# A change to a kernel

A Trainium2 kernel in raw Bass. Each change is traced through the code before it is run; then its result is given, and at the end why.

## The inputs

From the reference program:

~~~python
kernel_name = 'mk_decoder_postln_d1_seqx_r8_6ca796'
~~~

The reference program's inputs, by name, type and shape:

~~~text
x: float32 [32, 128, 128]
ctx_1024: float32 [32, 128, 128]
mask_BxS2_bf0: bool [32, 128]
L0_attn_wq: float32 [128, 128]
L0_attn_wk: float32 [128, 128]
L0_attn_wv: float32 [128, 128]
L0_attn_wo: float32 [128, 128]
L0_xattn_Wq: float32 [128, 128]
L0_xattn_bq: float32 [128]
L0_xattn_Wk: float32 [128, 128]
L0_xattn_bk: float32 [128]
L0_xattn_Wv: float32 [128, 128]
L0_xattn_bv: float32 [128]
L0_ffn_Wr: float32 [8, 128]
L0_ffn_br: float32 [8]
L0_ffn_W1: float32 [8, 512, 128]
L0_ffn_b1: float32 [8, 512]
L0_ffn_W2: float32 [8, 128, 512]
L0_ffn_b2: float32 [8, 128]
L0_ffn_gamma: float32 [128]
L0_ffn_beta: float32 [128]
~~~

## The kernel

This version passes the check below. Parts that the changes do not touch are left out, as marked.

~~~python
from contextlib import ExitStack
import concourse.bass as bass
from concourse import mybir
def decoder_layer(nc, x, ctx_1024, mask, wq, wk, wv, wo, Wq, bq, Wk, bk, Wv, bv,
                  Wr, br, W1, b1, W2, b2, gamma, beta, out):
    F32, BF16, F16 = mybir.dt.float32, mybir.dt.bfloat16, mybir.dt.float16
    U8, U32, I32 = mybir.dt.uint8, mybir.dt.uint32, mybir.dt.int32
    ALU, ACT, AX = mybir.AluOpType, mybir.ActivationFunctionType, mybir.AxisListType
    B, P, D = x.shape
    H, HD = 16, D // 16
    E, F = W1.shape[0], W1.shape[1]
    FC = F // P
    TB = 4
    T = B // TB
    NT = TB * P
    HS = 64
    HR = P // HS
    HG = H // HR
    X_SCALE = 8.0
    NEG = -1e30
# ... lines 21 to 37 stand in the diff
    with ctx:
        def sb(name, shape, dt=F32):
            return ctx.enter_context(nc.sbuf_tensor(name, shape, dt))
# ... lines 41 to 55 left out
            def settle(self):
                self.eng.wait_ge(self.s, self.n + self.turn)
        X = sb("X", [P, B + TB, D])
# ... lines 59 to 101 left out
        ones = sb("ones", [P, P])
# ... lines 103 to 112 left out
        PS = ctx.enter_context(nc.psum_tensor("PS", [P, 8, 512], F32))
# ... lines 114 to 136 left out
        consts = ctx.enter_context(nc.semaphore("consts"))
        route_consts = ctx.enter_context(nc.semaphore("route_consts"))
# ... lines 139 to 164 left out
        TC = D + H
# ... lines 166 to 286 left out
        w_first = sb("w_first", [P, TB])
        oh = sb("oh", [P, 2, TB, E])
# ... lines 289 to 310 stand in the diff
        unused_ids = sb("unused_ids", [P, NU, 2], I32)
        pad = sb("pad", [P, PR, RW])
# ... lines 313 to 315 left out
        xs = nc.dram_tensor("xs", [E * B * P + U, RW], F32, kind="Internal").ap()
        ys = nc.dram_tensor("ys", [2 * B * P + NU * U, D], F32, kind="Internal").ap()
# ... lines 318 to 324 left out
        ou = [floats[:, first + 2 * D * n:first + 2 * D * (n + 1)].rearrange("p (s d) -> p s d", s=2)
              for first in (0, 1280) for n in range(OD // 2)]
        xuT = [halves[:, 1536 + 2 * U * n:1536 + 2 * U * (n + 1)].rearrange("p (a t) -> p a t", a=2) for n in range(2)]
        h_hi, h_lo = ([halves[:, 4096 + FC * U * n:4096 + FC * U * (n + 1)].rearrange("p (c t) -> p c t", c=FC)
                       for n in part] for part in ((0, 1), (2, 3)))
        rows2 = W2_raw[:].rearrange("p a b -> p (a b)")
        zb = [rows2[:, NT * n:NT * (n + 1)].rearrange("p (i d) -> p i d", i=TB) for n in range(4)]
        yb = [rows2[:, NT * n:NT * (n + 1)].rearrange("p (i d) -> p i d", i=TB) for n in range(4, 8)]
# ... lines 333 to 357 left out
        run_ready = ctx.enter_context(nc.semaphore("run_ready"))
# ... lines 359 to 362 left out
        count_psum = ctx.enter_context(nc.semaphore("count_psum"))
        count_read = ctx.enter_context(nc.semaphore("count_read"))
# ... lines 365 to 374 left out
        sent = [ctx.enter_context(nc.semaphore(f"sent{n}")) for n in range(OD)]
# ... lines 376 to 398 left out
        def turns(eng, lag, slot, chain=None, steps=0):
# ... lines 400 to 402 left out
            with eng.Fori(0, (T - lag) // 2) as pair:
                if chain:
                    first = chain.n
# ... lines 406 to 409 left out
            if chain:
                made = chain.n - first
# ... lines 412 to 414 left out
        def slots(j, side, first, end, by=1):
            return QK[:, j, side, :, 0:6 * HD].rearrange("p h (s d) -> p h s d", d=HD)[:, :, first:end:by, :]
# ... lines 417 to 430 left out
            return 0 <= u - 3 < T - 1
        def sent_by(eng, j):
# ... lines 433 to 442 stand in the diff
        block = ctx.enter_context(nc.Block())
        def bcast_dma(eng, dst, src, s):
            eng.dma_start(dst, src.rearrange("(a n) -> a n", a=1).broadcast_to((P, src.shape[0]))).then_inc(s, 16)
        @block.sync
        def _(sp):
# ... lines 448 to 451 left out
            sp.dma_start(X[:, 0:TB, :], x[0:TB].rearrange("b s d -> s b d")).then_inc(x0_in, 16)
            sp.dma_start(X[:, TB:2 * TB, :], x[TB:2 * TB].rearrange("b s d -> s b d")).then_inc(x1_in, 16)
            sp.dma_start(W1_raw[:], W1.rearrange("e (c p) d -> p (e c) d", p=P)).then_inc(w1_in, 16)
            sp.dma_start(X[:, 2 * TB:B, :], x[2 * TB:B].rearrange("b s d -> s b d")).then_inc(x_in, 16)
# ... lines 456 to 468 left out
            def a_slot(u, parity, there, j):
                l, i = divmod(j - 4, TB)
# ... lines 471 to 487 left out
            def load_unit(j):
# ... lines 489 to 491 left out
                row = sp.value_load(unit_tab[0:1, 0, j:j + 1], min_val=0, max_val=UNUSED)
                sp.dma_start(xu[j % XD], xs[bass.ds(row, U), :].rearrange("(s p) r -> p s r", p=P)).then_inc(unit_in[j % XD], 16)
            def load_rows(t):
                n = t % 4
                if t >= 4:
                    sp.wait_ge(stored[n], 16)
                for a, buffer in enumerate((zb[n], yb[n])):
                    first = B * P * a + NT * t
                    sp.dma_start(buffer, ys[first:first + NT, :].rearrange("(b p) d -> p b d", p=P)
                                 ).then_inc(yrow_in[n], 16)
# ... lines 502 to 508 stand in the diff
                load_unit(j)
            for t in range(T - 2, T):
                posted_by(sp, t)
# ... lines 512 to 530 stand in the diff
                sp.wait_ge(stored[n], 16 * 2)
        @block.gpsimd
        def _(pool):
# ... lines 534 to 536 left out
            pool.memset(round_up[:], ROUND)
            pool.memset(round_down[:], -ROUND).then_inc(consts, 1)
            ch(pool.memset(sel[:], 1.0))
            pool.memset(ones[:], 1.0).then_inc(consts, 1)
            pool.memset(half[:], -0.5).then_inc(consts, 1)
            ch.settle()
            for m in (ident, ident16):
                pool.affine_select(out=m[:], in_=m[:], compare_op=ALU.not_equal, fill=1.0, base=0,
                                   pattern=[[-1, P]], channel_multiplier=1).then_inc(consts, 1)
            pool.iota(eiota[:], pattern=[[0, TB], [1, E]], base=0, channel_multiplier=0,
                      allow_small_or_imprecise_dtypes=True).then_inc(consts, 1)
            ch(pool.memset(diag[:], 0.0))
            ch.settle()
            for part in range(3):
                ch(pool.affine_select(out=diag[:, part, :], in_=diag[:, part, :], compare_op=ALU.not_equal,
                                      fill=1.0, base=-E * part, pattern=[[-1, E]], channel_multiplier=1))
            ch.settle()
            ch(pool.tensor_tensor(diag_sum[:], diag[:, 0, :], diag[:, 1, :], ALU.add))
            ch.settle()
            ch(pool.tensor_tensor(diag_sum[:], diag_sum[:], diag[:, 2, :], ALU.add))
# ... lines 557 to 561 left out
            pool.memset(X[:, B:B + TB, :], 0.0)
# ... lines 563 to 568 left out
            pool.affine_select(out=minus_ident[:], in_=minus_ident[:], compare_op=ALU.not_equal, fill=-1.0, base=0,
                               pattern=[[-1, P]], channel_multiplier=1).then_inc(consts, 1)
            ch(pool.memset(pad[:], 0.0))
# ... lines 572 to 580 stand in the diff
            pool.iota(pad[:, :, D].bitcast(I32), pattern=[[0, PR]], base=2 ** 20, channel_multiplier=0
                      ).then_inc(pad_ready, 1)
            pool.affine_select(out=tri16[:], in_=tri16[:], compare_op=ALU.is_gt, fill=0.0, base=0,
                               pattern=[[1, P]], channel_multiplier=-1).then_inc(route_consts, 1)
            pool.affine_select(out=identh[:], in_=identh[:], compare_op=ALU.not_equal, fill=1.0, base=0,
                               pattern=[[-1, P]], channel_multiplier=1).then_inc(route_consts, 1)
# ... lines 587 to 593 stand in the diff
            def invert_rms(n, first, end):
                pool.wait_ge(x_ms, n)
                pool.tensor_tensor(rms1[:, first:end], ssq1[:, first:end], half[:, first:end], ALU.pow).then_inc(x_rms, 1)
# ... lines 597 to 611 left out
            def y_rows(t):
# ... lines 613 to 615 left out
                ch(pool.tensor_tensor(f2[:], inv2[:], w_mean[:, 3:4].broadcast_to((P, TB)), ALU.mult))
                pool.tensor_tensor(rs2[:], rms2[:], s2[:], ALU.mult).then_inc(rs2_ready, 1)
            def first_scales(t):
                after(pool, mv1_ready, t + 1)
                after(pool, x1_ready, t)
                ch(pool.tensor_tensor(ve1[:], mv1[:, :, 1], norm_eps[:], ALU.add))
# ... lines 622 to 627 left out
            def weigh(u, j):
                k, i = TB * u + j, (j - 2) % TB
                after(pool, e1_ready, k - 1)
                rows = prod2[:, i % 2, :].rearrange("p (t c) -> p t c", c=TC)
                a = rows[:, :, D:TC].unsqueeze(2)
                v = v1[:, i, :].rearrange("p (t d a) -> p t d a", a=1, t=H)
                pool.tensor_tensor(rows[:, :, 0:D].rearrange("p t (d h) -> p t d h", d=HD),
                                   a.broadcast_to((P, H, HD, H)), v.broadcast_to((P, H, HD, H)), ALU.mult
# ... lines 636 to 669 left out
            def number_rows(t):
# ... lines 671 to 674 left out
                ch(pool.iota(staged[:, t % 2, :, :, D].bitcast(I32), pattern=[[P, TB], [B * P, 2]], base=NT * t,
                             channel_multiplier=1))
# ... lines 677 to 680 left out
            def post_rows(t, i, a):
                pool.indirect_dma_start(xs[:], bass.IndirectOffsetOnAxis(ap=spot_u[:, t % 2, a, i:i + 1], axis=0),
                                        staged[:, t % 2, i, a, :], None).then_inc(posted[t % 2], 16)
            def b_slot(u, parity, there, j):
# ... lines 685 to 695 left out
                if there(-l):
# ... lines 697 to 709 left out
                    for side, low in enumerate((5, 2)):
                        last = pool.tensor_tensor(slots(i, side, low, low + 1)[:, :, 0, :], heads(qk_rest[:, side]),
                                                  slots(i, side, 1, 2)[:, :, 0, :], ALU.subtract)
# ... lines 713 to 731 left out
            def send(j):
                pool.wait_ge(ids_ready, j + 1)
                pool.wait_ge(ou_ready, j + 1)
                for s in range(2):
                    pool.indirect_dma_start(ys[:], bass.IndirectOffsetOnAxis(ap=ids[:, j % KD, s:s + 1].bitcast(U32), axis=0),
                                            ou[j % OD][:, s, :], None).then_inc(sent[j % OD], 16)
# ... lines 738 to 740 left out
            def add_beta(t):
                pool.wait_ge(y_summed, t + 1)
                pool.tensor_tensor(X[:, TB * t:TB * t + TB, :], X[:, TB * t:TB * t + TB, :],
                                   bet[:].unsqueeze(1).broadcast_to((P, TB, D)), ALU.add).then_inc(x2_beta, 1)
            def center(t):
                invert(t, ve3, rstd3, ve3_ready, rstd3_ready)
                add_beta(t)
            def finish(t):
                invert(t, ve4, rstd4, ve4_ready, rstd4_ready)
            invert_roots(T + 1)
            number_rows(T - 2)
            for i in range(TB):
                for a in range(2):
# ... lines 754 to 767 stand in the diff
            finish(4)
            center(7)
            finish(5)
            finish(6)
            finish(7)
        @block.tensor
        def _(pe):
            pe.wait_ge(consts, 7)
            pe.wait_ge(w_sums_ready, 1)
            pe.matmul(PS[:, 0, 0:4], ones[:], w_abs[:], start=True, stop=True).then_inc(first_psum, 1)
# ... lines 778 to 781 left out
            def expert(g):
# ... lines 783 to 788 left out
                for n in range(4):
                    c = 4 * g + n
                    pe.matmul(PS[:, banks[0], n * P:(n + 1) * P], W1_raw[:, c, :], ident[:], start=True, stop=False)
                    pe.matmul(PS[:, banks[0], n * P:(n + 1) * P], w_last[:, c:c + 1].broadcast_to((P, P)), minus_ident[:],
# ... lines 793 to 866 left out
            def turn_tile(t):
                after(pe, x2_ready, t + 1)
                need(pe, rank_read, t)
                for i in range(TB):
                    last = pe.transpose(PS[:, 6, i * P:(i + 1) * P], X[:, TB * t + i, :], ident[:])
# ... lines 872 to 881 left out
            def rank(t):
                pe.wait_ge(pick_ready, t + 1)
                need(pe, run_ready, t)
                ranks = PS[:, 6, 0:TB * E].rearrange("p (a e) -> p a e", a=TB)
# ... lines 886 to 896 stand in the diff
                after(pe, x1_ready, u + 1)
                after(pe, qT_ready, TB * u - 1)
                for i in range(TB):
                    last = pe.transpose(PS[:, 4, i * P:(i + 1) * P], X[:, TB * u + i, :], ident[:])
# ... lines 901 to 909 left out
            def b_slot(u, parity, there, j):
# ... lines 911 to 916 left out
                def half_scores(a, left, right, used, ready):
                    for g in range(HG // 2):
                        for r in range(HR):
                            rows = slice(HS * r, HS * r + used)
                            last = pe.matmul(PS[:, 2 * a + r, g * P:(g + 1) * P], left[rows, HG // 2 * a + g, :],
                                             right[rows, HG // 2 * a + g, :], start=True, stop=True)
                    last.then_inc(ready, 1)
                def route_step(j):
# ... lines 925 to 927 left out
                    if j == 0:
                        turn_tile(u - 3)
                    elif j == 1:
                        score_experts(u - 3)
                    elif j == 3:
                        rank(u - 3)
                k = TB * u + j - 1
                l, i = divmod(j - 3, TB)
                if there(-l):
                    after(pe, qT_ready, k - 1)
# ... lines 938 to 944 left out
                l, i = divmod(j - 1, TB)
                if there(-l):
# ... lines 947 to 954 left out
                        pe.wait_ge(xT_ready, u - 2)
                    if route_turn(u) and j == 2:
# ... lines 957 to 964 stand in the diff
                if there(-((j - 7) // TB)):
                    after(pe, outT_ready, k - 5)
# ... lines 967 to 970 left out
                l, i = divmod(j - 4, TB)
# ... lines 972 to 976 left out
                l, i = divmod(j - 2, TB)
# ... lines 978 to 981 left out
                def half_outputs(a):
                    l, i = divmod(j - 6, TB)
# ... lines 984 to 994 left out
                def half_shifted(a):
                    l, i = divmod(j - 5, TB)
                    if there(-l):
                        after(pe, qmT_ready, k - 3)
                        after(pe, max_done, 2 * (k - 2) + a + 1 if there(-((j - 3) // TB)) else 2 * B)
                        after(pe, p_ready, 2 * (k - 5) + a + 1)
# ... lines 1001 to 1009 stand in the diff
                    after(pe, qmT_ready, k - 2)
                    spread(4, i, 0, qT_psum)
# ... lines 1012 to 1023 left out
            pe.matmul(PS[:, 7, 0:2], ones[0:2, :], w_top_diag[:], start=True, stop=True).then_inc(w_top_spread, 1)
# ... lines 1025 to 1046 left out
            def turn_over(j):
                pe.wait_ge(unit_in[j % XD], 16 * (j // XD + 1))
                need(pe, xuT_ready, j)
                rows = xu[j % XD].bitcast(F16)
                turned = PS[:, 7, 0:U].bitcast(F16).rearrange("p (a s t) -> p a s t", a=2, s=2)
                for part in range(2):
                    for s in range(2):
                        last = pe.transpose(turned[:, part, s, :], rows[:, s, part * D:(part + 1) * D], identh[:])
                last.then_inc(t_psum, 1)
            def up(j, e):
# ... lines 1057 to 1059 left out
                for c in range(FC):
                    h = PS[:, 2 * (j % 2) + c // 2, (c % 2) * U:(c % 2 + 1) * U]
# ... lines 1062 to 1082 left out
            def route_last(n):
                if n == 0:
                    turn_tile(T - 1)
                elif n == 1:
                    score_experts(T - 1)
                elif n == 2:
# ... lines 1089 to 1095 stand in the diff
            owner_of = {}
            for j in range(NU):
                if j == NUS[0]:
# ... lines 1099 to 1101 left out
                if j + 2 < NU:
# ... lines 1103 to 1107 left out
            down(NU - 1, owner_of[NU - 1])
        @block.scalar
        def _(act):
            def x_squares(first, end):
                for b in range(first, end):
                    last = act.activation(Y[:, b, :], X[:, b, :], ACT.Square, accum_out=ssq1[:, b:b + 1])
# ... lines 1114 to 1130 left out
            def round_x(t):
                after(act, xqT_psum, t)
                after(act, xq_ready, t)
                for i in range(TB):
                    last = act.activation(x_up[:, i, :], X[:, batch(t, i), :], ACT.Identity, bias=round_up[:],
# ... lines 1136 to 1254 left out
            def clear_rows(n):
# ... lines 1256 to 1260 left out
                if n == 0:
                    act.dma_start(xs[UNUSED:UNUSED + U, :].rearrange("(p r) d -> p (r d)", p=P),
                                  pad[:, 0:U // P, :].rearrange("p r d -> p (r d)")).then_inc(padded, 16)
# ... lines 1264 to 1347 left out
            def unit_out(j):
                act.wait_ge(o_psum, j + 1)
                act.wait_ge(ids_ready, j + 1)
                if j >= OD:
                    sent_by(act, j - OD)
                for s in range(2):
                    last = act.activation(ou[j % OD][:, s, :], PS[:, 4 + j % 2, s * D:(s + 1) * D], ACT.Copy,
# ... lines 1355 to 1362 left out
            def normalise_again(t):
                act.wait_ge(shift4_ready, t + 1)
                for i in range(TB):
                    last = act.activation(zb[t % 4][:, i, :], zb[t % 4][:, i, :], ACT.Identity, bias=shift4[:, t % 4, i:i + 1],
                                          scale=rstd4[:, t % 4, i:i + 1])
                last.then_inc(o4_ready, 1)
            second_norm(T + 1)
            for j in range(NU):
# ... lines 1371 to 1375 left out
                    high_rows(T - 1)
                if j == 4:
# ... lines 1378 to 1391 stand in the diff
            normalise_again(4)
            normalise(7)
            normalise_again(5)
            normalise_again(6)
            normalise_again(7)
        @block.vector
        def _(dve):
# ... lines 1399 to 1404 left out
            dve.tensor_reduce(w_abs[:], w_raw[:], AX.X, ALU.add, apply_absolute_value=True).then_inc(w_sums_ready, 1)
            dve.wait_ge(x0_in, 16)
            step(dve.tensor_reduce(amax1[:, 0:TB], X[:, 0:TB, :], AX.X, ALU.max, apply_absolute_value=True))
# ... lines 1408 to 1414 left out
            dve.tensor_scalar(ssq1[:, 0:TB], ssq1[:, 0:TB], 1.0 / D, 1e-6, ALU.mult, ALU.add).then_inc(x_ms, 1)
            settle()
            step(dve.tensor_scalar(w_t[:], w_t[:], ROUND, -ROUND, ALU.add, ALU.add))
# ... lines 1418 to 1420 left out
            def x_scales(first, end):
                b = slice(first, end)
# ... lines 1423 to 1437 left out
            def pair_weights():
# ... lines 1439 to 1441 left out
                dve.tensor_tensor(w_pairs[:].rearrange("p (h t d) -> p h t d", h=H, t=H), q.broadcast_to((P, H, H, HD)),
                                  k.broadcast_to((P, H, H, HD)), ALU.add).then_inc(w_pairs_ready, 1)
# ... lines 1444 to 1449 left out
            def mean_squares(n, first, end):
                dve.wait_ge(x_sq, n)
                dve.tensor_scalar(ssq1[:, first:end], ssq1[:, first:end], 1.0 / D, 1e-6, ALU.mult, ALU.add).then_inc(x_ms, 1)
# ... lines 1453 to 1460 left out
            def place_biases():
# ... lines 1462 to 1465 left out
                dve.tensor_tensor(W1_raw[:, :, D - 1], PS[:, 7, 0:E * FC], w_last[:], ALU.add).then_inc(w_ready, 1)
# ... lines 1467 to 1471 left out
            def largest_weights():
                settle()
                step(dve.tensor_reduce(w_top_abs[:, 0:1], w_top[:], AX.X, ALU.max))
                dve.tensor_reduce(w_top_abs[:, 1:2], w2_top[:], AX.X, ALU.max).then_inc(w_abs_ready, 1)
# ... lines 1476 to 1528 left out
            def norm_stats(z, bn, mv, ve, ready, minus_mean=None):
# ... lines 1530 to 1537 left out
                dve.tensor_scalar(ve[:], mv[:, :, 1], 1e-5, None, ALU.add).then_inc(ready, 1)
# ... lines 1539 to 1602 left out
            def a_slot(u, parity, there, j):
                first = isinstance(u, int) and u == 0
                k = TB * u + j
                if first and j == 0:
# ... lines 1607 to 1609 left out
                    dve.tensor_scalar(ssq1[:, TB:2 * TB], ssq1[:, TB:2 * TB], 1.0 / D, 1e-6, ALU.mult, ALU.add).then_inc(x_ms, 1)
# ... lines 1611 to 1645 left out
                if not isinstance(u, int):
                    step(dve.tensor_reduce(w2_top[:, bass.ds(k - 2 * TB, 1)], w2_flat[:, bass.ds(W2_STEP * k - 2 * TB * W2_STEP, W2_PART)],
                                           AX.X, ALU.max, apply_absolute_value=True))
            turns(dve, 2, a_slot, ch, A_STEPS)
            def second_stats(u):
# ... lines 1651 to 1653 left out
                step(dve.tensor_tensor(z2[:], att2[:], X[:, tile(u - 2), :], ALU.add))
# ... lines 1655 to 1660 left out
            def pick_experts(t):
# ... lines 1662 to 1670 left out
                dve.tensor_tensor(gap[:], top[:, :, 1], top[:, :, 0], ALU.subtract).then_inc(gap_ready, 1)
# ... lines 1672 to 1676 left out
                for a in range(2):
                    step(dve.tensor_tensor(oh[:, a], eiota[:], topf[:, :, a:a + 1].broadcast_to((P, TB, E)),
                                           ALU.is_equal))
# ... lines 1680 to 1686 stand in the diff
                dve.wait_ge(pick_ready, t + 1)
                step(dve.tensor_reduce(picked[:], mask16[:].rearrange("p a e -> p e a"), AX.X, ALU.add))
                dve.wait_ge(eg_ready, t + 1)
                step(dve.tensor_scalar(eg1[:], eg[:], 1.0, None, ALU.add))
# ... lines 1691 to 1696 left out
                dve.tensor_tensor(oh_spot[:], oh[:], PS[:, 6, 0:TB * E].rearrange("p (a e) -> p a e", a=TB).unsqueeze(1)
                                  .broadcast_to((P, 2, TB, E)), ALU.mult).then_inc(rank_read, 1)
                dve.tensor_tensor(run, run, picked[:], ALU.add).then_inc(run_ready, 1)
                dve.wait_ge(rank_read, t + 1)
# ... lines 1701 to 1744 stand in the diff
                    if there(-((j - 3) // TB)):
                        after(dve, score_psum, 2 * (k - 2) + a + 1)
                        dve.tensor_reduce(half_heads(m2[:], a), banks(a).rearrange("p r (g t) -> p r g t", t=P),
                                          AX.X, ALU.max).then_inc(max_done, 1)
                half_max(0)
                l, i = divmod(j - 1, TB)
                if there(-l):
# ... lines 1752 to 1755 left out
                    step(dve.tensor_tensor(Va[:, (TB * parity + j - 1) % 8], p[:, 2], b_qkv[:, 2], ALU.add))
                    dve.tensor_tensor(qk_f[:, i % 2], p[:, 0:2], b_qkv[:, 0:2], ALU.add).then_inc(qkv_copied, 1)
                l, i = divmod(j - 7, TB)
# ... lines 1759 to 1768 left out
                l, i = divmod(j - 2, TB)
# ... lines 1770 to 1774 left out
                l, i = divmod(j - 3, TB)
                if there(-l):
# ... lines 1777 to 1782 left out
                    step(dve.tensor_tensor(m_rest[:, 0], m_neg[:], parts3[:, :, 0], ALU.subtract))
# ... lines 1784 to 1786 left out
                    dve.tensor_tensor(parts3[:, :, 2], m_rest[:, 0], parts3[:, :, 1], ALU.subtract
# ... lines 1788 to 1791 left out
                    if j == 3:
                        second_norm(u)
                if route_turn(u) and j == 1:
# ... lines 1795 to 1802 stand in the diff
            join_largest()
            context(T, 1)
            weight_scales()
# ... lines 1806 to 1836 left out
            def turn_copy(j):
                dve.wait_ge(t_psum, j + 1)
                need(dve, h_psum, 2 * (j - 1))
                dve.tensor_copy(xuT[j % 2].rearrange("p a t -> p (a t)"), PS[:, 7, 0:U].bitcast(F16)).then_inc(xuT_ready, 1)
            def h_low(j, q):
                dve.wait_ge(h_hi_ready, 2 * j + q + 1)
                dve.scalar_tensor_tensor(h_lo[j % 2][:, 2 * q:2 * q + 2, :].rearrange("p a b -> p (a b)"),
                                         PS[:, 2 * (j % 2) + q, :], 0.0,
                                         h_hi[j % 2][:, 2 * q:2 * q + 2, :].rearrange("p a b -> p (a b)"),
                                         ALU.max, ALU.subtract).then_inc(h_lo_ready, 1)
            def sum_rows(t):
                z = zb[t % 4]
                dve.wait_ge(yrow_in[t % 4], 16 * 2 * (t // 4 + 1))
                step(dve.tensor_tensor(z, z, yb[t % 4], ALU.add))
                settle()
                dve.tensor_tensor(z, z, X[:, TB * t:TB * t + TB, :], ALU.add).then_inc(y_summed, 1)
# ... lines 1853 to 1855 left out
            def center(t):
                dve.wait_ge(rstd3_ready, t + 1)
                dve.scalar_tensor_tensor(shift3[:, t % 4], mv3[:, t % 4, :, 0], -1.0, rstd3[:, t % 4], ALU.mult, ALU.mult
                                         ).then_inc(shift3_ready, 1)
            def scale_rows(t):
                z = zb[t % 4]
                dve.wait_ge(n3_ready, t + 1)
                step(dve.tensor_tensor(z, z, gam[:].unsqueeze(1).broadcast_to((P, TB, D)), ALU.mult))
                dve.wait_ge(x2_beta, t + 1)
                settle()
                step(dve.tensor_tensor(z, z, X[:, TB * t:TB * t + TB, :], ALU.add))
                settle()
                need(dve, o4_ready, t - 3)
                norm_stats(z, bn4[:, t % 4], mv4[:, t % 4], ve4[:, t % 4], ve4_ready)
            def finish(t):
                dve.wait_ge(rstd4_ready, t + 1)
                dve.scalar_tensor_tensor(shift4[:, t % 4], mv4[:, t % 4, :, 0], -1.0, rstd4[:, t % 4], ALU.mult, ALU.mult
                                         ).then_inc(shift4_ready, 1)
# ... lines 1874 to 1878 left out
            for j in range(NU):
                for q in range(2):
                    h_low(j, q)
                if j + 2 < NU:
                    keep_ids(j + 2)
                    turn_copy(j + 2)
                if j == 3:
# ... lines 1886 to 1904 stand in the diff
            sum_rows(6)
            center(5)
            scale_rows(4)
            sum_rows(7)
            center(6)
            scale_rows(5)
            finish(4)
            center(7)
            scale_rows(6)
            finish(5)
            scale_rows(7)
            finish(6)
            finish(7)
# ... lines 1918 to 1935 left out
~~~

## The check

Each version is built for the chip and then run in the instruction-level simulator with its race detector on. The run must end, and the outputs must be finite and agree with the reference within bounds. A version can fail by a data race, a semaphore race, a deadlock, NaN or inf, wrong values, a read of memory that it has not written, or a refusal by the build. The simulator fills memory that was never written with NaN and refuses most reads of bytes that still belong to an earlier tile. The race detector takes semaphore waits and drains, with what follows from them, as order. Queue order serves between TensorE's matmuls and transposes, except in the row-tile case below; on another engine it does not order a compute instruction's write after an earlier compute instruction's read, whatever the distance. It also counts as data races, when nothing orders them, two engines on one PSUM bank and 32-partition quadrant, reads included; two matmuls from different row tiles of one tiling mode into one bank and quadrant; and two Pool instructions in which different Q7 cores both read or both write the same 16 partitions, the cores being counted from each operand's start partition. A wait on an engine's compute instruction covers its earlier compute instructions. Most reads of SBUF or PSUM bytes last written under another tensor's name are refused, padding included.

## Change 1, to the kernel above

~~~diff
--- before.py
+++ after.py
@@ -21,17 +21,20 @@
     ROUND = 1.5 * 2.0 ** 23
     A_STEPS = 78
     A_POOL_STEPS = 16
-    GROUPS = ((0, 4), (4, T))
+    EARLY = 4
+    FULL = 5
     U = 2 * P
-    CAP = [NT * (end - first) for first, end in GROUPS]
-    BASE = [E * NT * first for first, end in GROUPS]
-    NUS = [2 * NT * (end - first) // U + E - 1 for first, end in GROUPS]
-    NU = sum(NUS)
+    CAP = B * P
+    NU = 2 * NT * T // U + E - 1
+    FULL_UNITS = -(-(2 * NT * FULL - E * (U - 1)) // U)
+    NUS = (FULL_UNITS, NU - FULL_UNITS)
+    EARLY_UNITS = 2 * NT * EARLY // U + E - 1
     UNUSED = E * B * P
     RW = D + 16
     PR = 8
     XD, OD, KD = 5, 6, 8
-    FIRST_FINAL = NUS[0] + 5
+    FIRST_FINAL = EARLY_UNITS + 5
+    FINAL_STEP = 3
     PADS = 4 * TB + 1
     CREDIT = 16
     ctx = ExitStack()
@@ -289,22 +292,31 @@
         oh_spot = sb("oh_spot", [P, 2, TB, E])
         xT = sb("xT", [P, NT])
         mask16 = sb("mask16", [P, TB, E], BF16)
-        run_first = sb("run_first", [P, 2, E])
-        run16 = sb("run16", [P, 2, E], BF16)
+        run_first = sb("run_first", [P, E])
+        run16 = sb("run16", [P, E], BF16)
         picked = sb("picked", [P, E])
         spot = sb("spot", [P, 2, TB])
         spot_u = sb("spot_u", [P, 2, 2, TB], U32)
         tri16 = sb("tri16", [P, P], BF16)
         ones16 = sb("ones16", [P, P], BF16)
         identh = sb("identh", [P, P], F16)
-        unit_no = sb("unit_no", [P, NUS[0]])
+        unit_no = sb("unit_no", [P, NUS[1]])
+        expert_row = sb("expert_row", [P, E])
         units = sb("units", [P, E])
-        ends = sb("ends", [P, E])
-        past = sb("past", [P, NUS[0], E])
-        owner = sb("owner", [P, NUS[0]])
-        first_unit = sb("first_unit", [P, NUS[0]])
-        in_use = sb("in_use", [P, NUS[0]])
-        row_f = sb("row_f", [P, NUS[0]])
+        seen = sb("seen", [P, E])
+        taken = sb("taken", [P, E])
+        reached = sb("reached", [P, E])
+        lens = sb("lens", [P, 2 * E])
+        ends = sb("ends", [P, 2 * E])
+        starts = sb("starts", [P, 2 * E])
+        rows_from = sb("rows_from", [P, 2 * E])
+        shifts = sb("shifts", [P, 2 * E])
+        done = sb("done", [P, 2 * E])
+        past = sb("past", [P, NUS[1], 2 * E])
+        owner = sb("owner", [P, NUS[1]])
+        wrapped = sb("wrapped", [P, NUS[1]])
+        in_use = sb("in_use", [P, NUS[1]])
+        row_f = sb("row_f", [P, NUS[1]])
         unit_tab = sb("unit_tab", [P, 2, NU], I32)
         ids = sb("ids", [P, KD, 2], I32)
         w_rows = sb("w_rows", [P, KD, 2])
@@ -433,10 +445,6 @@
             eng.wait_ge(sent[j % OD], 32 * (j // OD + 1))
         def posted_by(eng, t):
             eng.wait_ge(posted[t % 2], 16 * 2 * TB * (t // 2 + 1))
-        def group_of(t):
-            return 0 if t < GROUPS[0][1] else 1
-        def unit_group(j):
-            return 0 if j < NUS[0] else 1
         def need(eng, s, n):
             if n > 0:
                 eng.wait_ge(s, n)
@@ -502,7 +510,7 @@
             def store_tile(t):
                 sp.wait_ge(o4_ready, t + 1)
                 sp.dma_start(out[TB * t:TB * (t + 1)].rearrange("b s d -> s b d"), zb[t % 4]).then_inc(stored[t % 4], 16)
-            for t in range(GROUPS[0][1] - 2, GROUPS[0][1]):
+            for t in range(FULL - 2, FULL):
                 posted_by(sp, t)
             sp.wait_ge(tab_ready, 1)
             for j in range(NUS[0]):
@@ -512,19 +520,19 @@
             sp.wait_ge(tab_ready, 2)
             for j in range(NUS[0], NU):
                 load_unit(j)
-                if j == FIRST_FINAL:
-                    for n in range(NUS[0] - OD, NUS[0]):
+                if j == FIRST_FINAL + 4:
+                    for n in range(EARLY_UNITS - OD, EARLY_UNITS):
                         sent_by(sp, n)
-                    for t in range(4):
-                        load_rows(t)
-                if j >= FIRST_FINAL + 11 and (j - FIRST_FINAL - 11) % 4 == 0:
-                    store_tile((j - FIRST_FINAL - 11) // 4)
-            for t in range((NU - FIRST_FINAL - 12) // 4 + 1, 4):
+                if 0 <= j - FIRST_FINAL - 4 < EARLY:
+                    load_rows(j - FIRST_FINAL - 4)
+            for t in range(EARLY - 1):
                 store_tile(t)
             for n in range(NU - OD, NU):
                 sent_by(sp, n)
-            for t in range(4, T):
+            for t in range(4, T - 1):
                 load_rows(t)
+            store_tile(EARLY - 1)
+            load_rows(T - 1)
             for t in range(4, T):
                 store_tile(t)
             for n in range(4):
@@ -572,9 +580,10 @@
             ch(pool.memset(tri16[:], 1.0))
             ch(pool.memset(identh[:], 0.0))
             ch(pool.memset(b2_rows[:], 0.0))
-            for g in range(2):
-                ch(pool.iota(run_first[:, g, :], pattern=[[CAP[g] // P, E]], base=BASE[g] // P, channel_multiplier=0,
-                             allow_small_or_imprecise_dtypes=True))
+            ch(pool.iota(run_first[:], pattern=[[CAP // P, E]], base=0, channel_multiplier=0,
+                         allow_small_or_imprecise_dtypes=True))
+            ch(pool.iota(expert_row[:], pattern=[[CAP, E]], base=0, channel_multiplier=0,
+                         allow_small_or_imprecise_dtypes=True))
             ch.settle()
             pool.memset(xT[3 * P // 4:P, :], X_SCALE).then_inc(xT_bias_set, 1)
             pool.wait_ge(xT_bias_set, 1)
@@ -587,7 +596,7 @@
             pool.memset(ones16[:], 1.0).then_inc(route_consts, 1)
             pool.tensor_copy(run16[:], run_first[:]).then_inc(route_consts, 1)
             pool.iota(unused_ids[:], pattern=[[U, NU], [P, 2]], base=2 * B * P, channel_multiplier=1).then_inc(route_consts, 1)
-            pool.iota(unit_no[:], pattern=[[1, NUS[0]]], base=0, channel_multiplier=0,
+            pool.iota(unit_no[:], pattern=[[1, NUS[1]]], base=0, channel_multiplier=0,
                       allow_small_or_imprecise_dtypes=True).then_inc(route_consts, 1)
             pool.wait_ge(x_ms, 2)
             pool.tensor_tensor(rms1[:, TB:2 * TB], ssq1[:, TB:2 * TB], half[:, TB:2 * TB], ALU.pow).then_inc(x_rms, 1)
@@ -754,14 +763,17 @@
                     post_rows(T - 2, i, a)
             for j in range(NU):
                 send(j)
-                if j == 5:
+                if j == 3:
                     number_rows(T - 1)
-                if 5 <= j < 5 + 2 * TB:
-                    post_rows(T - 1, (j - 5) // 2, (j - 5) % 2)
-                if j >= FIRST_FINAL - 1 and (j - FIRST_FINAL + 1) % 4 == 0 and (j - FIRST_FINAL + 1) // 4 < 4:
-                    center((j - FIRST_FINAL + 1) // 4)
-                if j >= FIRST_FINAL + 2 and (j - FIRST_FINAL - 2) % 4 == 0 and (j - FIRST_FINAL - 2) // 4 < 4:
-                    finish((j - FIRST_FINAL - 2) // 4)
+                    for i in range(TB):
+                        for a in range(2):
+                            post_rows(T - 1, i, a)
+                t, n = divmod(j - FIRST_FINAL + 1, FINAL_STEP)
+                if 0 <= t < EARLY and n == 0:
+                    center(t)
+                if 0 <= t < EARLY - 1 and n == 2:
+                    finish(t)
+            finish(EARLY - 1)
             center(4)
             center(5)
             center(6)
@@ -886,11 +898,11 @@
                 pe.matmul(ranks, tri16[:], mask16[:], start=True, stop=False)
                 for i in range(1, TB):
                     pe.matmul(ranks[:, i:TB, :], ones16[:], mask16[:, 0:TB - i, :], start=False, stop=False)
-                pe.matmul(ranks, ones16[:], run16[:, group_of(t), :].unsqueeze(1).broadcast_to((P, TB, E)),
+                pe.matmul(ranks, ones16[:], run16[:].unsqueeze(1).broadcast_to((P, TB, E)),
                           start=False, stop=True).then_inc(rank_psum, 1)
-            def count(g):
-                pe.wait_ge(run_ready, GROUPS[g][1])
-                pe.matmul(PS[:, 6, 0:E], ones16[:], run16[:, g, :], start=True, stop=True).then_inc(count_psum, 1)
+            def count(t):
+                pe.wait_ge(run_ready, t)
+                pe.matmul(PS[:, 6, 0:E], ones16[:], run16[:], start=True, stop=True).then_inc(count_psum, 1)
             def turn_rows(u):
                 if u == 0:
                     after(pe, pair_ready, 2 * B)
@@ -957,8 +969,8 @@
                         pe.wait_ge(lg_copied, u - 2)
                     if route_turn(u - 1) and j == 0:
                         pe.wait_ge(rank_read, u - 3)
-                    if j == 3 and u == GROUPS[0][1] + 3:
-                        pe.wait_ge(count_read, 1)
+                    if j == 3 and u in (EARLY + 3, FULL + 3):
+                        pe.wait_ge(count_read, 1 if u == EARLY + 3 else 2)
                     pe.matmul(PS[:, bank, 0:D], x1T[:, i, :], W_T[:, 0, :], start=True, stop=True)
                     pe.matmul(PS[:, bank, D:3 * D], cT[:, i, :], W_T[:, 1:3, :].rearrange("p a d -> p (a d)"),
                               start=True, stop=True).then_inc(proj_psum, 1)
@@ -1001,9 +1013,9 @@
                         half_scores(a, KT[:, i], QmT[:, i % 2], 6 * HD + 4, scoreT_psum)
                 half_shifted(0)
                 route_step(j)
-                if j == 2 and u == GROUPS[0][1] + 3:
+                if j == 2 and u in (EARLY + 3, FULL + 3):
                     after(pe, qkv_copied, min(k + 1, B))
-                    count(0)
+                    count(u - 3)
                 half_outputs(0)
                 l, i = divmod(j - 2, TB)
                 if there(-l):
@@ -1089,7 +1101,7 @@
                     rank(T - 1)
                 elif n == 3:
                     pe.wait_ge(rank_read, T)
-                    count(1)
+                    count(T)
             pe.wait_ge(tab_ready, 1)
             turn_over(0)
             turn_over(1)
@@ -1378,14 +1390,13 @@
                     second_weight(T - 1)
                 if j > 0:
                     unit_out(j - 1)
-                t, n = divmod(j - FIRST_FINAL, 4)
-                if 0 <= t < 4 and n == 2:
+                t, n = divmod(j - FIRST_FINAL, FINAL_STEP)
+                if 0 <= t < EARLY and n == 1:
                     normalise(t)
-                if 0 <= t - 1 < 4 and n == 1:
+                if 0 <= t - 1 < EARLY and n == 0:
                     normalise_again(t - 1)
             unit_out(NU - 1)
-            for t in range((NU - FIRST_FINAL - 2) // 4, 4):
-                normalise_again(t)
+            normalise_again(EARLY - 1)
             normalise(4)
             normalise(5)
             normalise(6)
@@ -1680,7 +1691,7 @@
                 settle()
                 dve.tensor_tensor(mask16[:], oh[:, 0], oh[:, 1], ALU.add).then_inc(pick_ready, 1)
             def place_rows(t):
-                run = run16[:, group_of(t), :]
+                run = run16[:]
                 dve.wait_ge(x_hi_ready, t + 1)
                 dve.scalar_tensor_tensor(staged_h[:, t % 2, :, 0, D:2 * D - 1], X[:, TB * t:TB * t + TB, 0:D - 1], X_SCALE,
                                          staged_h[:, t % 2, :, 0, 0:D - 1], ALU.mult, ALU.subtract).then_inc(x_lo_ready, 1)
@@ -1701,44 +1712,78 @@
                 step(dve.tensor_reduce(spot[:], oh_spot[:], AX.X, ALU.add))
                 settle()
                 dve.tensor_copy(spot_u[:, t % 2], spot[:]).then_inc(spot_ready, 1)
-            def schedule(g):
+            def count_units(n, of, added):
+                dve.wait_ge(count_psum, n)
+                dve.tensor_scalar(of[:], PS[:, 6, 0:E], 1.0 / U, added - 0.5 + 0.5 / U, ALU.mult, ALU.add).then_inc(count_read, 1)
+                dve.wait_ge(count_read, n)
+                step(dve.tensor_scalar(of[:], of[:], ROUND, -ROUND, ALU.add, ALU.add))
+                settle()
+                step(dve.scalar_tensor_tensor(of[:], run_first[:], -float(P) / U, of[:], ALU.mult, ALU.add))
+                settle()
+            def mark_seen():
+                count_units(1, seen, (U - 1.0) / U)
+            def make_table(g):
                 n = NUS[g]
-                numbers, firsts = unit_no[:, 0:n], first_unit[:, 0:n]
-                own, used, rows, pasts = owner[:, 0:n], in_use[:, 0:n], row_f[:, 0:n], past[:, 0:n, :]
-                ends_all = ends[:].unsqueeze(1).broadcast_to((P, n, E))
+                numbers, own, more, used, rows = unit_no[:, 0:n], owner[:, 0:n], wrapped[:, 0:n], in_use[:, 0:n], row_f[:, 0:n]
+                pasts = past[:, 0:n, :]
                 tab = slice(sum(NUS[0:g]), sum(NUS[0:g + 1]))
-                dve.wait_ge(count_psum, g + 1)
-                dve.tensor_scalar(units[:], PS[:, 6, 0:E], 1.0 / U, (U - 1.0) / U - 0.5 + 0.5 / U, ALU.mult, ALU.add
-                                  ).then_inc(count_read, 1)
-                dve.wait_ge(count_read, g + 1)
-                step(dve.tensor_scalar(units[:], units[:], ROUND, -ROUND, ALU.add, ALU.add))
-                settle()
-                step(dve.scalar_tensor_tensor(units[:], run_first[:, g, :], -0.5, units[:], ALU.mult, ALU.add))
-                settle()
-                step(dve.tensor_tensor_scan(ends[:], ones[:, 0:E], units[:], 0.0, ALU.mult, ALU.add))
-                settle()
-                step(dve.tensor_tensor(pasts, numbers.unsqueeze(2).broadcast_to((P, n, E)), ends_all, ALU.is_ge))
+                def per_unit(ap):
+                    return ap.unsqueeze(1).broadcast_to((P, n, 2 * E))
+                step(dve.tensor_tensor_scan(ends[:], ones[:, 0:2 * E], lens[:], 0.0, ALU.mult, ALU.add))
+                settle()
+                step(dve.tensor_tensor(pasts, numbers.unsqueeze(2).broadcast_to((P, n, 2 * E)), per_unit(ends[:]), ALU.is_ge))
+                step(dve.tensor_tensor(starts[:], ends[:], lens[:], ALU.subtract))
                 settle()
                 step(dve.tensor_reduce(own, pasts, AX.X, ALU.add))
-                settle()
-                step(dve.tensor_tensor(pasts, pasts, ends_all, ALU.mult))
-                settle()
-                step(dve.tensor_reduce(firsts, pasts, AX.X, ALU.max))
-                step(dve.tensor_scalar(used, own, E - 0.5, None, ALU.is_lt))
-                settle()
-                step(dve.tensor_tensor(firsts, numbers, firsts, ALU.subtract))
-                settle()
-                step(dve.tensor_scalar(firsts, firsts, float(U), float(BASE[g] - UNUSED), ALU.mult, ALU.add))
-                settle()
-                step(dve.scalar_tensor_tensor(rows, own, float(CAP[g]), firsts, ALU.mult, ALU.add))
+                step(dve.scalar_tensor_tensor(rows_from[:], starts[:], -float(U), rows_from[:], ALU.mult, ALU.add))
+                settle()
+                step(dve.tensor_tensor(shifts[:, 0:2 * E - 1], rows_from[:, 1:2 * E], rows_from[:, 0:2 * E - 1], ALU.subtract))
+                step(dve.memset(shifts[:, 2 * E - 1:2 * E], 0.0))
+                settle()
+                step(dve.tensor_tensor(pasts, pasts, per_unit(shifts[:]), ALU.mult))
+                step(dve.tensor_scalar(more, own, E - 0.5, -float(E), ALU.is_ge, ALU.mult))
+                step(dve.tensor_scalar(used, own, 2 * E - 0.5, None, ALU.is_lt))
+                settle()
+                step(dve.tensor_reduce(rows, pasts, AX.X, ALU.add))
+                step(dve.tensor_tensor(own, own, more, ALU.add))
+                settle()
+                step(dve.scalar_tensor_tensor(rows, numbers, float(U), rows, ALU.mult, ALU.add))
+                step(dve.tensor_scalar(own, own, E - 1.0, None, ALU.min))
+                settle()
+                step(dve.tensor_scalar(rows, rows, rows_from[:, 0:1], -float(UNUSED), ALU.add, ALU.add))
                 settle()
                 step(dve.tensor_tensor(rows, rows, used, ALU.mult))
-                step(dve.tensor_scalar(own, own, E - 1.0, None, ALU.min))
                 settle()
                 step(dve.tensor_scalar(rows, rows, float(UNUSED), None, ALU.add))
                 settle()
                 step(dve.tensor_copy(unit_tab[:, 0, tab], rows))
                 dve.tensor_copy(unit_tab[:, 1, tab], own).then_inc(tab_ready, 1)
+            def schedule_full():
+                count_units(2, units, 0.0)
+                step(dve.tensor_tensor(lens[:, 0:E], units[:], seen[:], ALU.min))
+                settle()
+                step(dve.tensor_tensor(lens[:, E:2 * E], units[:], lens[:, 0:E], ALU.subtract))
+                step(dve.tensor_copy(rows_from[:, 0:E], expert_row[:]))
+                step(dve.scalar_tensor_tensor(rows_from[:, E:2 * E], lens[:, 0:E], float(U), expert_row[:], ALU.mult, ALU.add))
+                settle()
+                make_table(0)
+                step(dve.tensor_scalar(done[:], starts[:], -1.0, float(NUS[0]), ALU.mult, ALU.add))
+                settle()
+                step(dve.tensor_scalar(done[:], done[:], 0.0, None, ALU.max))
+                settle()
+                step(dve.tensor_tensor(done[:], done[:], lens[:], ALU.min))
+                settle()
+                step(dve.tensor_tensor(taken[:], done[:, 0:E], done[:, E:2 * E], ALU.add))
+                settle()
+                step(dve.tensor_tensor(reached[:], taken[:], seen[:], ALU.max))
+            def schedule_rest():
+                count_units(3, units, (U - 1.0) / U)
+                step(dve.tensor_tensor(lens[:, 0:E], reached[:], taken[:], ALU.subtract))
+                step(dve.tensor_tensor(lens[:, E:2 * E], units[:], reached[:], ALU.subtract))
+                step(dve.scalar_tensor_tensor(rows_from[:, 0:E], taken[:], float(U), expert_row[:], ALU.mult, ALU.add))
+                step(dve.scalar_tensor_tensor(rows_from[:, E:2 * E], reached[:], float(U), expert_row[:], ALU.mult, ALU.add))
+                settle()
+                make_table(1)
             def b_slot(u, parity, there, j):
                 k = TB * u + j - 1
                 def half_max(a):
@@ -1795,8 +1840,10 @@
                     pick_experts(u - 3)
                 if route_turn(u) and j == 3:
                     place_rows(u - 3)
-                if j == 2 and u == GROUPS[0][1] + 3:
-                    schedule(0)
+                if j == 2 and u == EARLY + 3:
+                    mark_seen()
+                if j == 2 and u == FULL + 3:
+                    schedule_full()
             largest_weights()
             context(T, 0)
             pair_scores(T, 0)
@@ -1886,19 +1933,19 @@
                     pick_experts(T - 1)
                 if j == 4:
                     place_rows(T - 1)
-                if j == 6:
-                    schedule(1)
-                t, n = divmod(j - FIRST_FINAL, 4)
-                if 0 <= t < 4 and n == 0:
+                if j == 5:
+                    schedule_rest()
+                t, n = divmod(j - FIRST_FINAL, FINAL_STEP)
+                if 0 <= t - 1 < EARLY and n == 0:
+                    finish(t - 1)
+                if 0 <= t < EARLY and n == 0:
                     sum_rows(t)
-                if 0 <= t < 4 and n == 2:
+                if 0 <= t < EARLY and n == 1:
                     center(t)
-                if 0 <= t < 4 and n == 3:
+                if 0 <= t < EARLY - 1 and n == 2:
                     scale_rows(t)
-                if 0 <= t - 1 < 4 and n == 1:
-                    finish(t - 1)
-            for t in range((NU - FIRST_FINAL - 2) // 4, 4):
-                finish(t)
+            scale_rows(EARLY - 1)
+            finish(EARLY - 1)
             sum_rows(4)
             sum_rows(5)
             center(4)
~~~

### Trace

1. The diff in order.
 - Constants: one region per expert (`CAP = B * P`), `NU`, `NUS`, `EARLY`, `FULL`, `FINAL_STEP`.
 - SBUF: `run_first` and `run16` lose the group axis; `expert_row`, `seen`, `taken`, `reached`, `lens`, `starts`, `rows_from`, `shifts`, `done`, `wrapped` are new; `past` is wider.
 - SP: waits for tiles 3 and 4 before table 0; `load_rows` and `store_tile` move.
 - Pool: one `run_first` iota, an `expert_row` iota, the last posts after `send(3)`, new places for `center`/`finish`.
 - PE: `rank` and `count` read a single `run16`; there are three counts in PSUM bank 6 and two `count_read` waits.
 - ACT: the final phase steps by 3.
 - DVE: `count_units`, `mark_seen`, `make_table`, `schedule_full`, `schedule_rest`, final phase by 3.

2. Sizes. TB=4, T=8, P=128, NT=512; `zb` views give D=128. Eight NT-wide views of `W2_raw` fit E=8, FC=4. NU = 8192/256+7 = 39. FULL_UNITS = ceil((5120-2040)/256) = ceil(12.03) = 13, so NUS=(13,26). EARLY_UNITS=23, FIRST_FINAL=28. `unit_no` holds 26 numbers, enough for both tables.

3. Is bf16 `run16` still exact with all tiles in one counter? It starts at 32e, at most 224, and each partition adds at most 4 per tile, 32 in all. The maximum of 256 is exact in bf16. The ones matmul gives 4096e+count, an exact fp32 row address.

4. Rounding in `count_units`. With `added=0`, a count of 256m gives m-0.498 and 256m+255 gives m+0.498; both round to m, a floor. With 255/256 added it is a ceiling. The subtraction is 32e*128/256=16e, matching 4096e/256.

5. `make_table` by hand. `ends` is a scan over 16 lengths; `own` counts ends at or below the number. `rows_from[k]` loses `starts[k]*U`; the sum of passed shifts turns `rows_from[0]` into `rows_from[own]`; adding 256*number gives the row. own 8..15 wraps by 8; own 16 becomes 8, clipped to 7, and `used`=0 gives UNUSED. Each dependent pair has a `settle()` between. The `own` update sits after the settle that follows `more` and `used`. The last slot of `shifts` is set by memset. `rows_from[:, 0:1]` is an fp32 pointer scalar, which is legal on Vector.

6. Does table 0 read unposted rows? Its lengths total floor(c5/256) over the experts, at least 13, so all 13 entries are full units of tiles 0..4. SP waits `posted_by` 3 and 4: `posted[1]>=256`, `posted[0]>=384`. Later posts land beyond those rows. Table 1 has at most 39-13=26 units. `clear_rows` and its wait are partly left out; `PADS` is unchanged.

7. Are tiles 0..3 in `ys` after 23 units? If table 0 takes only early units, all early ones end at sum(seen) <= 16+7=23. If it reaches the second segment, at most one early unit per expert remains: 13+8=21. SP waits on `sent_by` 17..22 before `load_rows(0)`, which covers this.

8. `run16` is now updated for tile 4 after count(4). DVE `mark_seen` waits `count_psum` 1 in slot j=2, before `place_rows(4)` in j=3 writes it. Count 2 at u=8 sees `run_ready>=5`, from u=7 j=3. The third follows `run_ready` 8. Each read of `run16` closes before its next write.

9. Bank 6 at u=8. Count(5) writes `PS[:, 6, 0:E]` in j=2 and DVE reads it in `schedule_full`. Can `rank(5)` in PE slot j=3 write the bank during that read? The new `pe.wait_ge(count_read, ... 2)` is inside `if there(-l)` with l=0, where u=8 is out of range, so it does not run. `rank(5)` itself waits `pick_ready` 6 and `run_ready` 5, both earlier than the count's read. The Trainium skill's PSUM page makes such an overlap a collision.

10. Other waits before `route_step(3)` at u=8, with k=34: `after(pe, outT_ready, k - 5)` asks for 29, item 28. PE produces the outputs of item 28 (index j-6) at the end of slot j=2, and the DVE step indexed j-7 handles item 28 in slot j=3, behind `schedule_full` on the DVE queue. If that step feeds `outT`, the wait carries the count's read, as the DVE waits in `count_units` on `count_read` before going on. The producer of `outT_ready` is in lines left out. The unchanged `min(k + 1, B)` at the count only matters for u at or above 8, which fits this placement. No unordered access is shown by printed lines alone.

11. Routing tail. Pool blocks after `send(3)` on tile 7, whose placing is at DVE j=4. That needs `h_low(4)` and `turn_copy(6)`, neither of which needs a later send; ACT first waits on sends at `unit_out(6)`. `schedule_rest` at j=5 needs count(8). PE may issue it up to its iteration 6, needing xuT 8 from `turn_copy(7)`, which DVE runs earlier in j=5. No cycle is visible.

12. Final phase. DVE `sum_rows` falls at 28, 31, 34, 37; `center` at 29..38; `scale_rows` at 30, 33, 36 and after the loop. Pool `center` is after sends 27, 30, 33, 36, and its `finish` after 29, 32, 35. Pool `finish(0)` waits for DVE j=30, which needs ACT iteration 30 and sends through 24 at most. ACT `normalise` is at 29, 32, 35, 38 and `normalise_again` at 31, 34, 37, then once after. Order and counts agree on all three engines.

13. SP stores tiles 0..2, loads 4..6 behind `stored[n]>=16`, stores 3, loads 7. DVE does `finish(3)` before needing tile 4. The final `stored` value is 32 for each n. No deadlock.

14. First writes. `expert_row` is written by Pool before later `route_consts` increments. `lens`, `rows_from`, `done`, `seen` and `reached` are each written before use. `past` grows by 928 bytes and the other new tensors are small; a full total cannot be formed.

15. Forecast. Arithmetic, coverage of rows and waits hold. The riskiest access is `rank(5)` on bank 6 against the DVE read of count 2; the line expected to close it is `after(pe, outT_ready, k - 5)`, with some doubt because its producer is not printed. A data race is the alternative. A pass is the likelier result.

Verdict before the run: it passes the check (chance of passing: 66 in 100).

### Result

The version failed with a data race.

~~~text
PsumBankConflict: PSUM bank conflict (core 0): PE WRITE(PS) and the earlier DVE READ(PS) both use PSUM bank 6, partitions 0-31, and nothing orders them: the earlier instruction is DVE instruction #1132 and engine PE is only synchronized with DVE instructions through #1120.
Prior Instruction I-15175 : DVE TensorScalarPtr wait:S[count_psum]>=2 out=[dt.float32@units_set:[[8, 128], [1, 8]]] in=[dt.float32@PS_set+3072:[[4096, 128], [1, 8]], 0.00390625, -0.498046875] op0=AluOpType.mult reverse0=False op1=AluOpType.add reverse1=False apply_transpose=False is_tensor_scalar_addr=False is_scalar_tensor_tensor=False is_tensor_tensor_scan=False negate_second_output=False  update:S[count_read]++1
Current Instruction I-6523 :  PE Matmult wait:S[run_ready]>=5 out=[dt.float32@PS_set+3072:[[4096, 128], [1, 32]]] in=[dt.bfloat16@mask16_set:[[32, 128], [1, 32]], dt.bfloat16@tri16_set:[[128, 128], [1, 128]]] start_tensor_calc=True stop_tensor_calc=False tile_size=(128, 128) tile_position=(0, 0) 
~~~

## Trying a fix

Step 9 found it: DVE #1132 is the `count_psum` >= 2 read in `count_units`, and the PE matmul waiting `run_ready` >= 5 opens `rank(5)`. PE's knowledge ends at #1120, so step 10's hoped-for wait fails. `rank` itself must wait for `count_read` 2.

~~~diff
--- before.py
+++ after.py
@@ -895,4 +895,6 @@
                 pe.wait_ge(pick_ready, t + 1)
                 need(pe, run_ready, t)
+                if t == FULL:
+                    pe.wait_ge(count_read, 2)
                 ranks = PS[:, 6, 0:TB * E].rearrange("p (a e) -> p a e", a=TB)
                 pe.matmul(ranks, tri16[:], mask16[:], start=True, stop=False)
@@ -970,6 +972,6 @@
                     if route_turn(u - 1) and j == 0:
                         pe.wait_ge(rank_read, u - 3)
-                    if j == 3 and u in (EARLY + 3, FULL + 3):
-                        pe.wait_ge(count_read, 1 if u == EARLY + 3 else 2)
+                    if j == 3 and u == EARLY + 3:
+                        pe.wait_ge(count_read, 1)
                     pe.matmul(PS[:, bank, 0:D], x1T[:, i, :], W_T[:, 0, :], start=True, stop=True)
                     pe.matmul(PS[:, bank, D:3 * D], cT[:, i, :], W_T[:, 1:3, :].rearrange("p a d -> p (a d)"),
~~~

The second `count_read` increment sits on the reported DVE read, so `rank(5)` now writes bank 6 after it. `count(5)` is issued one slot earlier, and DVE reaches `schedule_full` before `place_rows(5)` needs the rank, so no cycle appears. The wait at u=7 keeps its value. No memory is added. The remaining risk is a later fault in table 1 or the final phase that this stop hid. Chance of passing: 80 in 100.

The patched version passed the check.

The pass confirms that waiting for `count_read` 2 before `rank(5)` removes the reported conflict; the patched version was not run on a chip. The patch cures the fault: PE's queue is held at `rank(5)` until the count is read. "`rank` itself must wait" is too strong: the same wait before the call in `route_step` would serve. The second hunk, not tested alone, drops a wait that never ran. The definition of `there` is left out, but the message bears this out: in the printed order the projection branch comes before `route_step(j)`, so the wait would have ordered `rank(5)` after the read, had it run.

## Why change 1 failed

The deciding rule is the one that the Trainium skill's PSUM page gives: two engines must not use one bank and quadrant at once. Before the change, the count at u=7 was protected by the wait in the projection branch, which runs there, and no rank followed the tail's count. On a chip the failing version is exposed, depending on timing (not run): wrong read data, or counts replaced by a matmul landing first.

The trace in hindsight. Step 9 had the fault, and step 10 discarded it. It quoted `after(pe, outT_ready, k - 5)` and supposed that DVE's branch indexed j-7, behind `schedule_full`, feeds that semaphore. No printed line says which engine increments `outT_ready`, and the message shows that no such order reaches PE before the rank. Step 15 rested the pass on that same guess, and its claim that the waits hold is false.

Step 10's remark on `min(k + 1, B)` is true but does not bear on the conflict: that wait orders the count after `qkv_copied`, not the rank after the count's read. The printed lines already gave the stronger evidence: the only printed `count_read` wait for this hazard sat in a branch whose condition fails at u = T.

These counts hold on a recount: 13 and 26 units, `FIRST_FINAL` 28, `posted` 256 and 384, and 928 bytes for `past`.

To carry over. When an event in a software pipeline is added in or moved to another turn, check that the branch holding its protecting wait still runs in that turn. If it does not, count a conflict on a PSUM bank as closed only when waits or drains that can be read in the code lead back, directly or through another engine, to the earlier access or a later compute instruction on its engine.
